# A change to a kernel

A Trainium2 kernel in raw Bass. Each change is traced through the code before it is run; then its result is given, and at the end why.

## The inputs

From the reference program:

~~~python
kernel_name = 'mk_metaformer_d1_conv_nchw512_r2_c18b30'
~~~

The reference program's inputs, by name, type and shape:

~~~text
x: float32 [8, 256, 32, 32]
L0_conv_qkv_w: float32 [768, 256, 1, 1]
L0_conv_agg_dw_w: float32 [768, 1, 5, 5]
L0_conv_agg_pw_w: float32 [768, 8, 1, 1]
L0_conv_proj_w: float32 [256, 512, 1, 1]
L0_conv_bn_gamma: float32 [256]
L0_conv_bn_beta: float32 [256]
L0_conv_bn_mean: float32 [256]
L0_conv_bn_var: float32 [256]
L0_ffn_router_w: float32 [11, 256]
L0_ffn_W1: float32 [6, 256, 341]
L0_ffn_b1: float32 [6, 341]
L0_ffn_W2: float32 [6, 341, 256]
L0_ffn_b2: float32 [6, 256]
~~~

## The kernel

This version passes the check below. Parts that the changes do not touch are left out, as marked.

~~~python
import numpy as np
from contextlib import ExitStack
import concourse.bass as bass
from concourse import mybir
F32 = mybir.dt.float32
F16 = mybir.dt.float16
U32 = mybir.dt.uint32
ALU = mybir.AluOpType
ACT = mybir.ActivationFunctionType
AX_X = mybir.AxisListType.X
P = 128
B, C, HH, WW = 8, 256, 32, 32
T = HH * WW
CT = C // P
QKV = 3 * C
QT = QKV // P
DIM = 8
TAPS = 5
E, F = 6, 341
FT = (E * F + P - 1) // P
NP_ = 11
CH = 512
NCH = T // CH
TT = T // P
HG = P // DIM
RD = P + HG
WB = 2
GB = 4
LAG = 3
X_SCALE, W_SCALE, G_SCALE = 256.0, 64.0, 16.0
LN_C_EPS, LN_T_EPS, ATT_EPS, BN_EPS = 1e-6, 1e-5, 1e-15, 1e-5
CENTER = (TAPS // 2) * TAPS + TAPS // 2
LAST_TAP = CENTER + 1
BASE_TAPS = [CENTER + TAPS, CENTER - TAPS, CENTER - 1, CENTER + 2 * TAPS, CENTER - 2 * TAPS, CENTER - 2]
PAIRS = (1, 2, 0)
def base_taps(s, m):
    return (0 if m in (2, 3) else len(BASE_TAPS)) if s == 0 else 3
def tap_order(s, pair):
    skip = BASE_TAPS[:base_taps(s, 2 * pair)] + [CENTER, LAST_TAP]
    return [CENTER] + [t for t in range(TAPS * TAPS) if t not in skip] + [LAST_TAP, None]
def tap_ops(s):
    return [(pair, tap, m) for pair in PAIRS for tap in tap_order(s, pair) for m in (2 * pair, 2 * pair + 1)]
def schedule():
    o = []
    waiting = []
    stream = [(s, f) for s in range(B) for f in range(NCH * FT)]
    todo = list(stream)
    given = set()
    def give(it):
        o.append(it)
        given.add(it)
    def second(k):
        s, n = stream[k]
        give(("second", s, n))
        if n % FT == FT - 1:
            give(("final", s, n // FT))
    def fill(k, s):
        for _ in range(k):
            if not todo or todo[0][0] > s:
                return
            i = len(stream) - len(todo)
            n = todo.pop(0)
            assert ("low", n[0], 1) in given
            give(("ffn",) + n)
            if i > 0:
                assert ("exp", stream[i - 1][0]) in given
                give(("gsplit",) + stream[i - 1])
            if i >= LAG:
                second(i - LAG)
    def based(items, n=1):
        for it in items:
            give(it)
            for b in waiting[:n]:
                give(b)
            del waiting[:n]
    def rest():
        for b in waiting:
            give(b)
        waiting.clear()
    def qkv(s, a, n=1):
        for m in (a, a + 1):
            based([("qkv", s, m, c) for c in range(NCH)], n)
            waiting.extend(("base", s, m, i) for i in range(base_taps(s, m)))
    def agg(s, a, n=1):
        based([("agg", s, m, c) for m in (a, a + 1) for c in range(NCH)], n)
    for j in range(-1, B + 2):
        d, c, a = 0 <= j < B, 1 <= j <= B, 0 <= j + 1 < B
        old, new = j - 2, j - 1
        n = 3 if j == 0 else 1
        if c:
            agg(new, 0)
            fill(1, old)
            for t in range(TT):
                based([("att", new, 1, t)])
                if t % 2:
                    fill(1, old)
            give(("scale", new, 1))
        if d:
            qkv(j, 0, n)
        if c:
            fill(1, old)
            based([("back", new, 1, ch, g) for ch in range(NCH) for g in range(2)])
            fill(1, old)
            based([("proj", new, ch, m) for ch in range(NCH) for m in range(CT)])
            give(("squares", new, 1))
            give(("sums", new, 1))
        if d:
            give(("relu_q", j))
            for t in range(TT):
                based([("tok", j, t)], n)
                if t % 2:
                    fill(1, old)
        if c:
            based([("stats", new, 1, 0)])
            give(("rnorm", new, 1))
            fill(2, old)
            based([("rbc", new, 1, ch) for ch in range(NCH)])
            give(("apply", new, 1))
            fill(2, old)
            give(("high", new, 1))
            give(("low", new, 1))
        if d:
            based([("kv", j, 0, g) for g in range(2)], n)
            give(("mask", j, 0))
        if c:
            based([("logits", new)])
        fill(NCH * FT, old)
        if a:
            give(("squares", j + 1, 0))
            give(("sums", j + 1, 0))
        if j == -1:
            give(("weights", 0))
        if c:
            give(("exp", new))
        fill(2, new)
        if a:
            based([("stats", j + 1, 0, i) for i in range(2)])
            give(("rnorm", j + 1, 0))
            fill(2, new)
            based([("rbc", j + 1, 0, ch) for ch in range(NCH)])
            give(("apply", j + 1, 0))
        if j == -1:
            give(("weights", 1))
        if d:
            for t in range(TT):
                based([("att", j, 0, t)], n)
                if t % 2:
                    fill(1, new)
            give(("scale", j, 0))
        if a:
            give(("high", j + 1, 0))
            give(("low", j + 1, 0))
        fill(2, new)
        if d:
            based([("back", j, 0, ch, g) for ch in range(NCH) for g in range(2)], n)
            rest()
            agg(j, 2)
            fill(1, new)
        if a:
            qkv(j + 1, 2)
            fill(1, new)
        if d:
            agg(j, 4)
            fill(1, new)
        if a:
            qkv(j + 1, 4)
            fill(1, new)
        if d:
            based([("kv", j, 1, g) for g in range(2)])
            give(("mask", j, 1))
        rest()
    k = len(stream)
    assert not todo
    give(("gsplit",) + stream[-1])
    for i in range(k - LAG, k):
        second(i)
    return o
ORDER = schedule()
BANKED = ("qkv", "agg", "kv", "stats", "rbc", "att", "back", "proj", "tok", "logits", "ffn")
FILL = {it: n for n, it in enumerate([it for it in ORDER if it[0] in BANKED])}
BASE_NO = {it[1:]: n + 1 for n, it in enumerate([it for it in ORDER if it[0] == "base"])}
def taps_before(s, pair):
    done = sum(len(tap_ops(i)) for i in range(s))
    return done + sum(2 * len(tap_order(s, p)) for p in PAIRS[:PAIRS.index(pair)])
def taps_done(s, pair):
    return taps_before(s, pair) + 2 * len(tap_order(s, pair))
def norm_before():
    runs = [(it[1], it[2]) for it in ORDER if it[0] == "squares"]
    return dict(zip(runs[1:], runs))
def sum_b_before():
    users, prev, table = {}, {}, {}
    for it in ORDER:
        if it[0] == "proj":
            prev, slots = dict(users), [it[3]]
        elif it[0] == "final":
            prev, slots = dict(users), range(CT)
        else:
            continue
        for m in slots:
            table[it[:2] + (it[2], m, it[0])] = prev.get(m)
            users[m] = (it[0], it[1], it[2])
    return table
NORM_BEFORE = norm_before()
SUM_B_BEFORE = sum_b_before()
def build(nc, x, w_qkv, w_dw, w_pw, w_proj, bn, bn_rows, w_router, w1, b1, w2, b2, parts, out):
    with ExitStack() as ctx:
        def sb(name, shape, dt=F32):
            return ctx.enter_context(nc.sbuf_tensor(name, shape, dt))
        def sem(name):
            return ctx.enter_context(nc.semaphore(name))
# ... lines 211 to 228 left out
        xa = sb("xa", [P, CT, T])
        nrm = sb("nrm", [P, CT, T])
        xh, xl = (sb(n, [P, CT, T], F16) for n in ("xh", "xl"))
        yrs = [sb(f"yr{i}", [P, CT, T]) for i in range(2)]
        ths, tls = ([sb(f"{n}{i}", [P, CT, T], F16) for i in range(2)] for n in ("th", "tl"))
        rb = sb("rb", [P, T])
        qkvs = sb("qkvs", [P, QT, T])
        dwo = sb("dwo", [P, QT, T])
        qr = sb("qr", [P, 2, T])
        kt = sb("kt", [P, TT, 2, P])
# ... lines 239 to 243 left out
        den = sb("den", [P, TT, 2, HG])
        sum_b = sb("sum_b", [P, 2, CH])
        hb = sb("hb", [P, GB, CH])
# ... lines 247 to 250 left out
        us = sb("us", [P, CT])
# ... lines 252 to 261 left out
        ewg = [sb(f"ewg{i}", [P, FT + E]) for i in range(2)]
# ... lines 263 to 267 left out
        dacc = ctx.enter_context(nc.psum_tensor("dacc", [P, 2, T], F32))
        acc = ctx.enter_context(nc.psum_tensor("acc", [P, CT, CH], F32))
        wbk = [ctx.enter_context(nc.psum_tensor(f"wbk{i}", [P, CH], F32)) for i in range(WB)]
# ... lines 271 to 274 left out
        x_loaded = sem("x_loaded")
# ... lines 276 to 292 left out
        bank_drained = sem("bank_drained")
        squared = [sem(f"squared{i}") for i in range(2)]
# ... lines 295 to 297 left out
        normed = [sem(f"normed{i}") for i in range(2)]
        high_made = [sem(f"high_made{i}") for i in range(2)]
        low_made = [sem(f"low_made{i}") for i in range(2)]
# ... lines 301 to 304 left out
        rden_made = [sem(f"rden_made{i}") for i in range(2)]
        att_scaled = [sem(f"att_scaled{i}") for i in range(2)]
        q_relued = sem("q_relued")
        y_made = sem("y_made")
        max_made = sem("max_made")
        exp_made = sem("exp_made")
        route = sem("route")
        g_high = sem("g_high")
        g_scaled = sem("g_scaled")
# ... lines 314 to 318 left out
        pool_gate = sem("pool_gate")
        dve_gate = sem("dve_gate")
        NB = CT * NCH
        ROUTE = 13
        block = ctx.enter_context(nc.Block())
        def drained(it):
            return FILL[it] + 1
        def clip(tap):
            dy, dx = tap // TAPS - TAPS // 2, tap % TAPS - TAPS // 2
            oy, iy, ny = max(0, -dy), max(0, dy), HH - abs(dy)
            ox, ix, nx = max(0, -dx), max(0, dx), WW - abs(dx)
            return (slice(oy, oy + ny), slice(ox, ox + nx)), (slice(iy, iy + ny), slice(ix, ix + nx))
        @block.sync
        def _(sp):
            sp.dma_start(wqr, w_qkv.rearrange("(k p) n -> p k n", p=P)).then_inc(wq_loaded, 16)
            sp.dma_start(xa[:], x[0].rearrange("(k p) n -> p k n", p=P)).then_inc(x_loaded, 16)
            sp.dma_start(w1r, w1.rearrange("(k p) n -> p k n", p=P)).then_inc(w1_loaded, 16)
            sp.dma_start(rws[:], w_router.rearrange("(k p) n -> p k n", p=P)).then_inc(w1_loaded, 16)
            sp.dma_start(bnc[:], bn).then_inc(bn_loaded, 16)
            for i in range(2):
                sp.dma_start(bnr[:, i, :], bn_rows[i:i + 1, :].to_broadcast([P, C])).then_inc(bn_loaded, 16)
            sp.dma_start(wp[:], w_proj.rearrange("(k p) n -> p k n", p=P)).then_inc(bn_loaded, 16)
            for i in range(2):
# ... lines 342 to 350 left out
            for i in range(2):
                sp.dma_start(yrs[i][:], x[i].rearrange("(k p) n -> p k n", p=P)).then_inc(yr_loaded, 16)
            for it in ORDER:
                if it[0] == "apply" and it[2] == 0 and it[1] + 1 < B:
                    s = it[1]
                    sp.wait_ge(normed[0], s * 2 + 2)
                    sp.dma_start(xa[:], x[s + 1].rearrange("(k p) n -> p k n", p=P)).then_inc(x_loaded, 16)
                elif it[0] == "final":
                    s, c = it[1:]
                    yr = yrs[s % 2]
                    sp.wait_ge(out_made, s * NB + (c + 1) * CT)
                    sp.dma_start(out[s, :, c * CH:(c + 1) * CH].rearrange("(k p) n -> p k n", p=P),
                                 yr[:, :, c * CH:(c + 1) * CH]).then_inc(out_stored, 16)
                    if c == NCH - 1 and s + 2 < B:
                        sp.wait_ge(out_stored, (s + 1) * (16 * NCH))
                        sp.dma_start(yr[:], x[s + 2].rearrange("(k p) n -> p k n", p=P)).then_inc(yr_loaded, 16)
            sp.wait_ge(out_stored, B * NCH * 16)
        @block.tensor
        def _(pe):
# ... lines 370 to 386 left out
            def split_product(dst, wh, wl, dh, dl, m, c):
                parts = [(w, d, k) for w, d in ((wh, dh), (wh, dl), (wl, dh)) for k in range(CT)]
                for i, (w, d, k) in enumerate(parts):
                    last = nc.tensor.matmul(dst, w[:, k, m * P:(m + 1) * P], d[:, k, c * CH:(c + 1) * CH],
                                            start=(i == 0), stop=(i == len(parts) - 1))
                return last
            def second(s, f):
                c, t = f // FT, f % FT
                pe.wait_ge(g_low, s * (NCH * FT) + (f + 1))
                for m in range(CT):
                    if t == 0 and s + c > 0:
                        pe.wait_ge(acc_drained, (s * NCH + c - 1) * CT + (m + 1))
                    for i, (w, d) in enumerate(((w2h, gh), (w2h, gl), (w2l, gh))):
                        last = nc.tensor.matmul(acc[:, m, :], w[:, t, m * P:(m + 1) * P], d[:, f % GB, :],
                                                start=(t == 0 and i == 0), stop=(t == FT - 1 and i == 2),
                                                skip_group_check=True)
                if t == FT - 1:
                    last.then_inc(summed_up, 1)
# ... lines 405 to 499 left out
        def _(act):
            act.wait_ge(consts_made, 1)
            def sum_b_free(it, m):
                prev = SUM_B_BEFORE[it[:2] + (it[2], m, it[0])]
                if prev:
                    act.wait_ge(y_made if prev[0] == "proj" else out_made, prev[1] * NB + prev[2] * CT + m + 1)
            for it in ORDER:
                what, s = it[:2]
                if what == "weights":
# ... lines 509 to 514 left out
                    else:
                        act.wait_ge(w1_centred, 4)
                        nc.scalar.activation(w1h[:], w1r, ACT.Copy, scale=W_SCALE).then_inc(w_high, 1)
                        act.wait_ge(w2_loaded, 32)
                        for i in range(2):
                            nc.scalar.activation(w2h[:, i * (FT // 2):(i + 1) * (FT // 2)], w2r[i], ACT.Copy,
                                                 scale=W_SCALE).then_inc(w_high, 1)
                    continue
                if what == "base":
# ... lines 524 to 526 left out
                    if i == 0:
                        if s == 0:
                            act.wait_ge(weights_ready, 1)
                        act.wait_ge(bank_drained, drained(("qkv", s, m, NCH - 1)))
                        (oy, ox), (iy, ix) = clip(BASE_TAPS[0])
                        d3 = dwo[:, m, :].rearrange("p (y x) -> p y x", x=WW)
                        ins = nc.scalar.activation(d3[:, oy, :], x3[:, iy, :], ACT.Copy, scale=w)
                    else:
                        if BASE_NO[s, m, i] > 2:
                            act.wait_ge(tap_added, BASE_NO[s, m, i] - 2)
                        ins = nc.scalar.activation(tapb[:, i % 2, :], qkvs[:, m, :], ACT.Copy, scale=w)
                    ins.then_inc(tap_scaled, 1)
                    continue
                if what == "high":
                    L = it[2]
                    for m in range(CT):
                        act.wait_ge(normed[L], s * 2 + (m + 1))
                        if L == 0:
                            nc.scalar.activation(xh[:, m, :], nrm[:, m, :], ACT.Copy).then_inc(high_made[0], 1)
                        else:
                            nc.scalar.activation(ths[s % 2][:, m, :], nrm[:, m, :], ACT.Copy,
                                                 accum_out=us[:, m:m + 1]).then_inc(high_made[1], 1)
                    continue
                if what == "gsplit":
                    f = it[2]
                    if f == 0:
                        act.wait_ge(route, s * ROUTE + ROUTE)
                    act.wait_ge(bank_drained, drained(("ffn", s, f)))
                    w = ewg[s % 2][:, f % FT:f % FT + 1]
                    nc.scalar.activation(gh[:, f % GB, :], hb[:, f % GB, :], ACT.Copy, scale=w).then_inc(g_high, 1)
                    continue
                if what == "squares":
                    L = it[2]
                    if L == 0:
                        act.wait_ge(x_loaded, s * 16 + 16)
                    else:
                        act.wait_ge(y_made, s * NB + NB)
                    if (s, L) in NORM_BEFORE:
                        ps, pL = NORM_BEFORE[s, L]
                        act.wait_ge(low_made[pL], ps * 2 + 2)
                    for m in range(CT):
                        nc.scalar.activation(nrm[:, m, :], (xa, yrs[s % 2])[L][:, m, :], ACT.Square
                                             ).then_inc(squared[L], 1)
                    continue
                if what == "relu_q":
                    act.wait_ge(bank_drained, drained(("qkv", s, 1, NCH - 1)))
                    for g in range(2):
                        nc.scalar.activation(qr[:, g, :], qkvs[:, g, :], ACT.Relu).then_inc(q_relued, 1)
                    continue
                if what == "exp":
                    act.wait_ge(max_made, s + 1)
                    nc.scalar.activation(ex[:, 0:NP_], lg[:, 0:NP_], ACT.Exp, bias=rt[:, 0:1],
                                         accum_out=rt[:, 1:2]).then_inc(exp_made, 1)
                    nc.scalar.activation(rt[:, 2:4], mx[:, 0:2], ACT.Exp, bias=rt[:, 0:1]).then_inc(exp_made, 1)
                    continue
                if what == "final":
                    c = it[2]
                    act.wait_ge(summed_up, s * NCH + (c + 1))
                    for m in range(CT):
                        sum_b_free(it, m)
# ... lines 587 to 592 left out
                n = FILL[it]
                act.wait_ge(bank_filled, n + 1)
                b = wbk[n % WB]
                if what == "qkv":
                    m, c = it[2:]
                    if c == 0 and m % 2 == 0 and s > 0:
                        act.wait_ge(taps, taps_done(s - 1, m // 2))
                        if m == 0:
                            act.wait_ge(q_relued, s * 2)
                    last = nc.scalar.activation(qkvs[:, m, c * CH:(c + 1) * CH], b[:], ACT.Copy,
                                                scale=1.0 / (X_SCALE * W_SCALE))
# ... lines 604 to 648 left out
        def _(pool):
            chain = [0]
            def after(ins):
                chain[0] += 1
                ins.then_inc(setup_pool, 1)
                pool.wait_ge(setup_pool, chain[0])
# ... lines 655 to 671 left out
            def norm_sums(s, L):
                src = (xa, yrs[s % 2])[L]
                if L == 0:
                    pool.wait_ge(x_loaded, s * 16 + 16)
                else:
                    pool.wait_ge(y_made, s * NB + NB)
                nc.gpsimd.tensor_tensor(rb[:, :], src[:, 0, :], src[:, 1, :], ALU.add).then_inc(summed[L], 1)
                pool.wait_ge(squared[L], s * 2 + 2)
                nc.gpsimd.tensor_tensor(nrm[:, 0, :], nrm[:, 0, :], nrm[:, 1, :], ALU.add).then_inc(summed[L], 1)
            def norm_scale(s, L):
                pool.wait_ge(bank_drained, drained(("stats", s, L, 1 - L)))
                m, q = st[L][:, 0, :], st[L][:, 1, :]
                nc.gpsimd.tensor_tensor(sv[L][:, 0, :], m, m, ALU.mult).then_inc(ln_chain[L], 1)
                pool.wait_ge(ln_chain[L], s * 4 + 1)
                nc.gpsimd.tensor_tensor(sv[L][:, 1, :], q, sv[L][:, 0, :], ALU.subtract).then_inc(ln_chain[L], 1)
                pool.wait_ge(ln_chain[L], s * 4 + 2)
                pool.sem_inc(pool_gate, 1)
                nc.gpsimd.tensor_scalar(sv[L][:, 2, :], sv[L][:, 1, :], 1.0, (LN_C_EPS, LN_T_EPS)[L], ALU.mult, ALU.add
                                        ).then_inc(ln_chain[L], 1)
                pool.wait_ge(ln_chain[L], s * 4 + 3)
                nc.gpsimd.tensor_tensor(sv[L][:, 3, :], sv[L][:, 2, :], mhalf[:], ALU.pow).then_inc(ln_chain[L], 1)
                pool.wait_ge(ln_chain[L], s * 4 + 4)
                nc.gpsimd.tensor_tensor(rb[:].rearrange("p (t n) -> p t n", n=P),
                                        ident[:].unsqueeze(1).to_broadcast([P, TT, P]),
                                        sv[L][:, 3, :].unsqueeze(2).to_broadcast([P, TT, P]),
                                        ALU.mult).then_inc(diag_made[L], 1)
            def norm_apply(s, L):
                src = (xa, yrs[s % 2])[L]
                pool.wait_ge(bank_drained, drained(("rbc", s, L, NCH - 1)))
                for m in range(CT):
                    nc.gpsimd.tensor_tensor(nrm[:, m, :], src[:, m, :], rb[:, :], ALU.mult).then_inc(normed[L], 1)
            def lows(s, L):
                high, low = ((xh, xl), (ths[s % 2], tls[s % 2]))[L]
                for m in range(CT):
                    pool.wait_ge(high_made[L], s * 2 + (m + 1))
                    nc.gpsimd.tensor_tensor(low[:, m, :], nrm[:, m, :], high[:, m, :], ALU.subtract
                                            ).then_inc(low_made[L], 1)
            def mask_kv(s, h):
                pool.wait_ge(bank_drained, drained(("kv", s, h, 1)))
                pool.sem_inc(pool_gate, 1)
                for g in range(2):
                    nc.gpsimd.tensor_tensor(kvm[:, g, 0:P], kvr[:, g, 0:P], blk[:], ALU.mult).then_inc(kvm_made[h], 1)
                    nc.gpsimd.tensor_scalar(kvm[:, g, P:RD], hm[:], kvr[:, g, P:P + 1], 0.0, ALU.mult, ALU.add
                                            ).then_inc(kvm_made[h], 1)
            def scale_att(s, h):
                for c in range(NCH):
                    pool.wait_ge(rden_made[h], s * 2 + (c + 1))
                    tl = slice(c * (CH // P), (c + 1) * (CH // P))
                    v = kt[:, tl].rearrange("p t g (h i) -> p (t g h) i", i=DIM)
                    r = den[:, tl].rearrange("p t g h -> p (t g h)").unsqueeze(2).to_broadcast([P, CH // P * 2 * HG, DIM])
                    nc.gpsimd.tensor_tensor(v, v, r, ALU.mult).then_inc(att_scaled[h], 1)
            for it in ORDER:
                what, s = it[:2]
                if what == "sums":
                    norm_sums(s, it[2])
                elif what == "base":
                    m, i = it[2:]
                    no = BASE_NO[s, m, i]
                    pool.wait_ge(tap_scaled, no)
                    d3 = dwo[:, m, :].rearrange("p (y x) -> p y x", x=WW)
                    if i == 0:
                        pool.sem_inc(pool_gate, 1)
                        ins = nc.gpsimd.memset(d3[:, HH - 1:HH, :], 0.0)
                    else:
                        pool.wait_ge(tap_added, no - 1)
                        (oy, ox), (iy, ix) = clip(BASE_TAPS[i])
                        t3 = tapb[:, i % 2, :].rearrange("p (y x) -> p y x", x=WW)
                        ins = nc.gpsimd.tensor_tensor(d3[:, oy, ox], d3[:, oy, ox], t3[:, iy, ix], ALU.add)
                    ins.then_inc(tap_added, 1)
                elif what == "low":
                    lows(s, it[2])
                elif what == "rnorm":
                    norm_scale(s, it[2])
                elif what == "apply":
                    norm_apply(s, it[2])
                elif what == "mask":
                    mask_kv(s, it[2])
                elif what == "scale":
                    scale_att(s, it[2])
                elif what == "proj":
                    c, m = it[2:]
                    if c == 0 and m == 0:
                        pool.wait_ge(yr_loaded, s * 16 + 16)
                    pool.wait_ge(bank_drained, drained(it))
                    v = yrs[s % 2][:, m, c * CH:(c + 1) * CH]
                    nc.gpsimd.tensor_tensor(v, v, sum_b[:, m, :], ALU.add).then_inc(y_made, 1)
                elif what == "final":
                    c = it[2]
                    for m in range(CT):
                        pool.wait_ge(acc_drained, s * NB + (c * CT + m + 1))
                        v = yrs[s % 2][:, m, c * CH:(c + 1) * CH]
                        nc.gpsimd.tensor_tensor(v, v, sum_b[:, m, :], ALU.add).then_inc(out_made, 1)
                elif what == "gsplit":
                    f = it[2]
                    no = s * (NCH * FT) + (f + 1)
                    pool.wait_ge(g_high, no)
                    pool.sem_inc(pool_gate, 1)
                    nc.gpsimd.tensor_scalar(hb[:, f % GB, :], hb[:, f % GB, :], ewg[s % 2][:, f % FT:f % FT + 1],
                                            0.0, ALU.mult, ALU.add).then_inc(g_scaled, 1)
                    pool.wait_ge(g_scaled, no)
                    nc.gpsimd.tensor_tensor(gl[:, f % GB, :], hb[:, f % GB, :], gh[:, f % GB, :], ALU.subtract
                                            ).then_inc(g_low, 1)
        @block.vector
        def _(dve):
            dve.wait_ge(q_means, 1)
            for k in range(CT):
                nc.vector.tensor_tensor(wqr[:, k, 0:CH], wqr[:, k, 0:CH], wbk[0][:], ALU.subtract).then_inc(q_centred, 1)
                nc.vector.tensor_tensor(wqr[:, k, CH:QKV], wqr[:, k, CH:QKV], wbk[1][:, 0:QKV - CH], ALU.subtract
                                        ).then_inc(q_centred, 1)
            dve.wait_ge(bn_loaded, 64)
            nc.vector.tensor_scalar(bnr[:, 1, :], bnr[:, 1, :], BN_EPS, None, ALU.add).then_inc(setup_dve, 1)
            nc.vector.tensor_scalar(bnc[:, 3, :], bnc[:, 3, :], BN_EPS, None, ALU.add).then_inc(setup_dve, 1)
            dve.wait_ge(q_high, 1)
            nc.vector.scalar_tensor_tensor(out=wql[:], in0=wqr, scalar=W_SCALE, in1=wqh[:],
                                           op0=ALU.mult, op1=ALU.subtract).then_inc(q_split, 1)
            dve.wait_ge(w1_means, 1)
            for k in range(CT):
# ... lines 789 to 795 left out
            dve.wait_ge(setup_dve, 4)
            nc.vector.tensor_tensor(bnr[:, 0, :], bnr[:, 0, :], bnr[:, 1, :], ALU.mult).then_inc(setup_dve, 1)
            nc.vector.tensor_tensor(bnc[:, 0, :], bnc[:, 0, :], bnc[:, 3, :], ALU.mult).then_inc(setup_dve, 1)
            dve.wait_ge(setup_dve, 6)
            nc.vector.tensor_tensor(bnc[:, 2, :], bnc[:, 2, :], bnc[:, 0, :], ALU.mult).then_inc(setup_dve, 1)
# ... lines 801 to 818 left out
            def rden_task(s, h, c):
                dve.wait_ge(bank_drained, drained(("att", s, h, (c + 1) * (CH // P) - 1)))
                tl = slice(c * (CH // P), (c + 1) * (CH // P))
                nc.vector.reciprocal(den[:, tl], den[:, tl]).then_inc(rden_made[h], 1)
            def max_task(s):
                dve.wait_ge(bank_drained, drained(("logits", s)))
                dve.sem_inc(dve_gate, 1)
                nc.vector.max(mx[:], lg[:]).then_inc(route, 1)
                dve.wait_ge(route, s * ROUTE + 1)
                dve.sem_inc(dve_gate, 1)
                nc.vector.max_index(ix[:], mx[:], lg[:]).then_inc(route, 1)
                nc.vector.tensor_scalar(rt[:, 0:1], mx[:, 0:1], -1.0, None, ALU.mult).then_inc(max_made, 1)
            def route_task(j):
                dve.wait_ge(exp_made, j * 2 + 2)
                nc.vector.reciprocal(rt[:, 4:5], rt[:, 1:2]).then_inc(route, 1)
                dve.wait_ge(route, j * ROUTE + 3)
                nc.vector.tensor_scalar(rt[:, 6:8], rt[:, 2:4], rt[:, 4:5], None, ALU.mult, ALU.add,
                                        accum_out=rt[:, 8:9]).then_inc(route, 1)
                nc.vector.tensor_copy(rt[:, 12:14], ix[:, 0:2]).then_inc(route, 1)
                dve.wait_ge(route, j * ROUTE + 5)
                nc.vector.reciprocal(rt[:, 9:10], rt[:, 8:9]).then_inc(route, 1)
                dve.wait_ge(route, j * ROUTE + 6)
                nc.vector.tensor_scalar(rt[:, 10:12], rt[:, 6:8], rt[:, 9:10], None, ALU.mult).then_inc(route, 1)
                dve.wait_ge(route, j * ROUTE + 7)
                for i in range(2):
                    ins = nc.vector.tensor_scalar(wsel[:, i, :], iota11[:], rt[:, 12 + i:13 + i], rt[:, 10 + i:11 + i],
                                                  ALU.is_equal, ALU.mult)
                ins.then_inc(route, 1)
                dve.wait_ge(route, j * ROUTE + 8)
                nc.vector.tensor_tensor(wsel[:, 0, :], wsel[:, 0, :], wsel[:, 1, :], ALU.add).then_inc(route, 1)
                dve.wait_ge(route, j * ROUTE + 9)
            def ew_task(j, par):
                nc.vector.tensor_tensor(ewt[:], pws[:], wsel[:, 0, :].unsqueeze(1).to_broadcast([P, FT + E, NP_]),
                                        ALU.mult).then_inc(ew_chain, 1)
                dve.wait_ge(ew_chain, j * 2 + 1)
                nc.vector.reduce_sum(ewr[:], ewt[:], axis=AX_X).then_inc(ew_chain, 1)
                dve.wait_ge(ew_chain, j * 2 + 2)
                nc.vector.scalar_tensor_tensor(out=ews[par][:], in0=ewr[:], scalar=1e-6, in1=ewr[:],
                                               op0=ALU.is_gt, op1=ALU.mult).then_inc(route, 1)
                dve.wait_ge(route, j * ROUTE + 10)
                nc.vector.tensor_tensor(obt[:], b2s[:], ews[par][:, FT:FT + E].unsqueeze(1).to_broadcast([P, CT, E]),
                                        ALU.mult).then_inc(route, 1)
                dve.wait_ge(route, j * ROUTE + 11)
                nc.vector.reduce_sum(obs[par][:], obt[:], axis=AX_X).then_inc(route, 1)
                dve.wait_ge(route, j * ROUTE + 12)
                nc.vector.tensor_scalar(ewg[par][:], ews[par][:], G_SCALE, None, ALU.mult).then_inc(route, 1)
            def small_task(what, s):
                if what[0] == "rden":
                    rden_task(s, what[1], what[2])
                elif what[0] == "max":
                    max_task(s)
                else:
                    route_task(s)
                    ew_task(s, s % 2)
            OF_LAST = {14: ("rden", 1, 0), 20: ("rden", 1, 1), 74: ("max",), 84: ("route",)}
            OF_THIS = {94: ("rden", 0, 0), 100: ("rden", 0, 1)}
            for s in range(B + 1):
                if s == B:
                    for n in sorted(OF_LAST):
                        small_task(OF_LAST[n], s - 1)
                    continue
                for n, (pair, tap, m) in enumerate(tap_ops(s)):
# ... lines 881 to 888 left out
                    if no > 1:
                        dve.wait_ge(taps, no - 1)
                    if tap is None:
                        ins = nc.vector.tensor_copy(o3[:, :, WW - 1:WW], a3[:, :, WW - 1:WW])
                    elif tap == CENTER:
                        w = dww[:, m, tap:tap + 1]
                        if base_taps(s, m):
                            dve.wait_ge(tap_added, BASE_NO[s, m, base_taps(s, m) - 1])
                            ins = nc.vector.scalar_tensor_tensor(out=dacc[:, m % 2, :], in0=qkvs[:, m, :], scalar=w,
                                                                 in1=dwo[:, m, :], op0=ALU.mult, op1=ALU.add)
                        else:
                            dve.wait_ge(bank_drained, drained(("qkv", s, m, NCH - 1)))
                            ins = nc.vector.tensor_scalar(dacc[:, m % 2, :], qkvs[:, m, :], w, None, ALU.mult)
                    else:
# ... lines 903 to 923 left out
def kernel(x, L0_conv_qkv_w, L0_conv_agg_dw_w, L0_conv_agg_pw_w, L0_conv_proj_w, L0_conv_bn_gamma, L0_conv_bn_beta,
# ... lines 925 to 927 left out
    def by_part(a):
        a = np.asarray(a)
        return a.reshape(C // DIM, 3, DIM, -1).transpose(1, 0, 2, 3).reshape(QKV, -1)
# ... lines 931 to 955 left out
    args = [nc.dram_tensor(n, a.shape, F32, kind="ExternalInput").ap() for n, a in arrays.items()]
    out = nc.dram_tensor("out", (B, C, T), F32, kind="ExternalOutput").ap()
# ... lines 958 to 961 left out
~~~

## The check

Each version is built for the chip and then run in the instruction-level simulator with its race detector on. The run must end, and the outputs must be finite and agree with the reference within bounds. A version can fail by a data race, a semaphore race, a deadlock, NaN or inf, wrong values, a read of memory that it has not written, or a refusal by the build. The simulator fills memory that was never written with NaN and refuses most reads of bytes that still belong to an earlier tile.

## Change 1, to the kernel above

~~~diff
--- before.py
+++ after.py
@@ -42,141 +42,181 @@
     return [(pair, tap, m) for pair in PAIRS for tap in tap_order(s, pair) for m in (2 * pair, 2 * pair + 1)]
 def schedule():
     o = []
+    given = set()
     waiting = []
     stream = [(s, f) for s in range(B) for f in range(NCH * FT)]
     todo = list(stream)
-    given = set()
-    def give(it):
-        o.append(it)
-        given.add(it)
+    def give(*items, n=1):
+        for it in items:
+            o.append(it)
+            given.add(it)
+            if it[0] in BANKED and n > 1:
+                base(n)
+    def base(n):
+        o.extend(waiting[:n])
+        del waiting[:n]
+    def rest():
+        base(len(waiting))
+    def add_base(s, a):
+        waiting.extend(("base", s, m, i) for m in (a, a + 1) for i in range(base_taps(s, m)))
     def second(k):
         s, n = stream[k]
         give(("second", s, n))
         if n % FT == FT - 1:
             give(("final", s, n // FT))
-    def fill(k, s):
+    def fill(k):
         for _ in range(k):
-            if not todo or todo[0][0] > s:
-                return
-            i = len(stream) - len(todo)
-            n = todo.pop(0)
-            assert ("low", n[0], 1) in given
-            give(("ffn",) + n)
-            if i > 0:
-                assert ("exp", stream[i - 1][0]) in given
-                give(("gsplit",) + stream[i - 1])
-            if i >= LAG:
-                second(i - LAG)
-    def based(items, n=1):
-        for it in items:
-            give(it)
-            for b in waiting[:n]:
-                give(b)
-            del waiting[:n]
-    def rest():
-        for b in waiting:
-            give(b)
-        waiting.clear()
-    def qkv(s, a, n=1):
-        for m in (a, a + 1):
-            based([("qkv", s, m, c) for c in range(NCH)], n)
-            waiting.extend(("base", s, m, i) for i in range(base_taps(s, m)))
-    def agg(s, a, n=1):
-        based([("agg", s, m, c) for m in (a, a + 1) for c in range(NCH)], n)
-    for j in range(-1, B + 2):
-        d, c, a = 0 <= j < B, 1 <= j <= B, 0 <= j + 1 < B
-        old, new = j - 2, j - 1
+            if todo and ("exp", todo[0][0]) in given:
+                i = len(stream) - len(todo)
+                give(("ffn",) + todo.pop(0))
+                if i > 0:
+                    give(("gsplit",) + stream[i - 1])
+                if i >= LAG:
+                    second(i - LAG)
+            base(1)
+    def left(s):
+        return sum(it[0] == s for it in todo)
+    def qkv(s, m):
+        return [("qkv", s, m, ch) for ch in range(NCH)]
+    def agg(s, m):
+        return [("agg", s, m, ch) for ch in range(NCH)]
+    def norm_in(s):
+        return [[("squares", s, 0, 0)], [("squares", s, 0, 1), ("sums", s, 0)],
+                [("stats", s, 0, 0)], [("stats", s, 0, 1), ("rnorm", s, 0)],
+                [("rbc", s, 0, 0), ("rbc", s, 0, 1)], [("apply", s, 0, 0)], [("apply", s, 0, 1)]]
+    def norm_out(s):
+        return [[("high", s, 0, 0)], [("low", s, 0, 0), ("high", s, 0, 1)], [("low", s, 0, 1)]]
+    give(("squares", 0, 0, 0), ("squares", 0, 0, 1), ("sums", 0, 0), ("weights", 0), ("stats", 0, 0, 0),
+         ("stats", 0, 0, 1), ("rnorm", 0, 0), ("rbc", 0, 0, 0), ("rbc", 0, 0, 1), ("apply", 0, 0, 0),
+         ("apply", 0, 0, 1), ("weights", 1), ("high", 0, 0, 0), ("low", 0, 0, 0), ("high", 0, 0, 1), ("low", 0, 0, 1))
+    give(*[it for m in range(2, QT) for it in qkv(0, m)])
+    add_base(0, 2)
+    add_base(0, 4)
+    for j in range(B + 1):
+        d, c, a, f = j < B, j >= 1, j + 1 < B, j + 2 < B
+        new, nxt = j - 1, j + 1
         n = 3 if j == 0 else 1
         if c:
-            agg(new, 0)
-            fill(1, old)
+            give(*agg(new, 0), *agg(new, 1))
+            if d:
+                add_base(j, 0)
+            fill(1)
             for t in range(TT):
-                based([("att", new, 1, t)])
-                if t % 2:
-                    fill(1, old)
-            give(("scale", new, 1))
+                give(("att", new, 1, t))
+                if t == 3:
+                    fill(1)
+                    give(("scale", new, 1, 0))
+            give(("scale", new, 1, 1))
+        if j == 0:
+            for group in norm_in(1)[:2]:
+                give(*group)
         if d:
-            qkv(j, 0, n)
+            give(*qkv(j, 0), *qkv(j, 1), n=n)
+            if j == 0:
+                add_base(0, 0)
+                for group in norm_in(1)[2:]:
+                    give(*group, n=n)
+        out = norm_out(nxt) if a else [[], [], []]
         if c:
-            fill(1, old)
-            based([("back", new, 1, ch, g) for ch in range(NCH) for g in range(2)])
-            fill(1, old)
-            based([("proj", new, ch, m) for ch in range(NCH) for m in range(CT)])
-            give(("squares", new, 1))
-            give(("sums", new, 1))
+            fill(2)
+            give(*[("back", new, 1, ch, g) for ch in range(NCH) for g in range(2)])
+            fill(1)
+            give(("proj", new, 0, 0), *out[0])
+            give(("proj", new, 0, 1))
+            give(("proj", new, 1, 0), *out[1])
+            give(("proj", new, 1, 1))
+        else:
+            give(*out[0], *out[1])
+        toks = [("tok", j, t) for t in range(TT)] if d else []
+        give(*toks[:2], n=n)
+        if c:
+            if not d:
+                fill(2)
+            give(*out[2], ("squares", new, 1, 0))
+            give(*toks[2:4])
+            give(("squares", new, 1, 1), ("sums", new, 1))
+            give(*toks[4:])
+        else:
+            give(*out[2], *toks[2:], n=n)
         if d:
-            give(("relu_q", j))
-            for t in range(TT):
-                based([("tok", j, t)], n)
-                if t % 2:
-                    fill(1, old)
+            give(("relu_q", j, 0))
+            give(("kv", j, 0, 0), ("kv", j, 0, 1), n=n)
+            give(("mask", j, 0), ("relu_q", j, 1))
         if c:
-            based([("stats", new, 1, 0)])
-            give(("rnorm", new, 1))
-            fill(2, old)
-            based([("rbc", new, 1, ch) for ch in range(NCH)])
-            give(("apply", new, 1))
-            fill(2, old)
-            give(("high", new, 1))
-            give(("low", new, 1))
+            fill(1)
+            give(("stats", new, 1, 0), ("rnorm", new, 1))
+            fill(1)
         if d:
-            based([("kv", j, 0, g) for g in range(2)], n)
-            give(("mask", j, 0))
+            give(*[("att", j, 0, t) for t in range(4)], n=n)
         if c:
-            based([("logits", new)])
-        fill(NCH * FT, old)
-        if a:
-            give(("squares", j + 1, 0))
-            give(("sums", j + 1, 0))
-        if j == -1:
-            give(("weights", 0))
+            fill(1 if d else 2)
+            give(("rbc", new, 1, 0), ("rbc", new, 1, 1), ("apply", new, 1, 0), ("apply", new, 1, 1))
+        if d:
+            give(("scale", j, 0, 0))
+            give(*[("att", j, 0, t) for t in range(4, TT)], n=n)
         if c:
+            give(("high", new, 1, 0))
+            fill(1 if d else 2)
+            give(("high", new, 1, 1))
+        if d:
+            give(("scale", j, 0, 1))
+        if c:
+            give(("low", new, 1, 0), ("low", new, 1, 1))
+            if a:
+                give(*qkv(nxt, 2))
+            give(("logits", new))
+        if d:
+            give(*[("back", j, 0, ch, g) for ch in range(NCH) for g in range(2)], n=n)
+        if c:
+            if a:
+                give(*qkv(nxt, 3))
+            else:
+                fill(1)
+            fill(left(new - 1) - 2)
             give(("exp", new))
-        fill(2, new)
-        if a:
-            based([("stats", j + 1, 0, i) for i in range(2)])
-            give(("rnorm", j + 1, 0))
-            fill(2, new)
-            based([("rbc", j + 1, 0, ch) for ch in range(NCH)])
-            give(("apply", j + 1, 0))
-        if j == -1:
-            give(("weights", 1))
+        rest() if j == 0 else None
         if d:
-            for t in range(TT):
-                based([("att", j, 0, t)], n)
-                if t % 2:
-                    fill(1, new)
-            give(("scale", j, 0))
-        if a:
-            give(("high", j + 1, 0))
-            give(("low", j + 1, 0))
-        fill(2, new)
+            give(*agg(j, 2), *agg(j, 3))
+            if a and c:
+                add_base(nxt, 2)
+        if j == 0:
+            give(*qkv(1, 2), *qkv(1, 3))
+            add_base(1, 2)
+        fill(2)
         if d:
-            based([("back", j, 0, ch, g) for ch in range(NCH) for g in range(2)], n)
-            rest()
-            agg(j, 2)
-            fill(1, new)
-        if a:
-            qkv(j + 1, 2)
-            fill(1, new)
-        if d:
-            agg(j, 4)
-            fill(1, new)
-        if a:
-            qkv(j + 1, 4)
-            fill(1, new)
-        if d:
-            based([("kv", j, 1, g) for g in range(2)])
+            for group in norm_in(j + 2) if f else [[]] * 4:
+                give(*group)
+                fill(1)
+            fill(1)
+            give(*agg(j, 4))
+            fill(1)
+            give(*agg(j, 5))
+            fill(1)
+            if a:
+                for m in (4, 5):
+                    for it in qkv(nxt, m):
+                        give(it)
+                        fill(1)
+                add_base(nxt, 4)
+            else:
+                fill(4)
+            give(("kv", j, 1, 0))
+            fill(2)
+            give(("kv", j, 1, 1))
+            fill(1)
             give(("mask", j, 1))
-        rest()
+            while left(new) > KEEP and new >= 0:
+                fill(1)
     k = len(stream)
-    assert not todo
+    fill(k)
+    rest()
     give(("gsplit",) + stream[-1])
     for i in range(k - LAG, k):
         second(i)
     return o
+KEEP = 9
+BANKED = ("qkv", "agg", "kv", "stats", "rbc", "att", "back", "proj", "tok", "logits", "ffn")
 ORDER = schedule()
-BANKED = ("qkv", "agg", "kv", "stats", "rbc", "att", "back", "proj", "tok", "logits", "ffn")
 FILL = {it: n for n, it in enumerate([it for it in ORDER if it[0] in BANKED])}
 BASE_NO = {it[1:]: n + 1 for n, it in enumerate([it for it in ORDER if it[0] == "base"])}
 def taps_before(s, pair):
@@ -185,7 +225,7 @@
 def taps_done(s, pair):
     return taps_before(s, pair) + 2 * len(tap_order(s, pair))
 def norm_before():
-    runs = [(it[1], it[2]) for it in ORDER if it[0] == "squares"]
+    runs = [(it[1], it[2]) for it in ORDER if it[0] == "squares" and it[3] == 0]
     return dict(zip(runs[1:], runs))
 def sum_b_before():
     users, prev, table = {}, {}, {}
@@ -351,7 +391,7 @@
             for i in range(2):
                 sp.dma_start(yrs[i][:], x[i].rearrange("(k p) n -> p k n", p=P)).then_inc(yr_loaded, 16)
             for it in ORDER:
-                if it[0] == "apply" and it[2] == 0 and it[1] + 1 < B:
+                if it[0] == "apply" and it[2:] == (0, CT - 1) and it[1] + 1 < B:
                     s = it[1]
                     sp.wait_ge(normed[0], s * 2 + 2)
                     sp.dma_start(xa[:], x[s + 1].rearrange("(k p) n -> p k n", p=P)).then_inc(x_loaded, 16)
@@ -538,14 +578,13 @@
                     ins.then_inc(tap_scaled, 1)
                     continue
                 if what == "high":
-                    L = it[2]
-                    for m in range(CT):
-                        act.wait_ge(normed[L], s * 2 + (m + 1))
-                        if L == 0:
-                            nc.scalar.activation(xh[:, m, :], nrm[:, m, :], ACT.Copy).then_inc(high_made[0], 1)
-                        else:
-                            nc.scalar.activation(ths[s % 2][:, m, :], nrm[:, m, :], ACT.Copy,
-                                                 accum_out=us[:, m:m + 1]).then_inc(high_made[1], 1)
+                    L, m = it[2:]
+                    act.wait_ge(normed[L], s * 2 + (m + 1))
+                    if L == 0:
+                        nc.scalar.activation(xh[:, m, :], nrm[:, m, :], ACT.Copy).then_inc(high_made[0], 1)
+                    else:
+                        nc.scalar.activation(ths[s % 2][:, m, :], nrm[:, m, :], ACT.Copy,
+                                             accum_out=us[:, m:m + 1]).then_inc(high_made[1], 1)
                     continue
                 if what == "gsplit":
                     f = it[2]
@@ -554,24 +593,25 @@
                     act.wait_ge(bank_drained, drained(("ffn", s, f)))
                     w = ewg[s % 2][:, f % FT:f % FT + 1]
                     nc.scalar.activation(gh[:, f % GB, :], hb[:, f % GB, :], ACT.Copy, scale=w).then_inc(g_high, 1)
+                    nc.scalar.activation(hb[:, f % GB, :], hb[:, f % GB, :], ACT.Copy, scale=w).then_inc(g_scaled, 1)
                     continue
                 if what == "squares":
-                    L = it[2]
-                    if L == 0:
-                        act.wait_ge(x_loaded, s * 16 + 16)
-                    else:
-                        act.wait_ge(y_made, s * NB + NB)
-                    if (s, L) in NORM_BEFORE:
-                        ps, pL = NORM_BEFORE[s, L]
-                        act.wait_ge(low_made[pL], ps * 2 + 2)
-                    for m in range(CT):
-                        nc.scalar.activation(nrm[:, m, :], (xa, yrs[s % 2])[L][:, m, :], ACT.Square
-                                             ).then_inc(squared[L], 1)
+                    L, m = it[2:]
+                    if m == 0:
+                        if L == 0:
+                            act.wait_ge(x_loaded, s * 16 + 16)
+                        else:
+                            act.wait_ge(y_made, s * NB + NB)
+                        if (s, L) in NORM_BEFORE:
+                            ps, pL = NORM_BEFORE[s, L]
+                            act.wait_ge(low_made[pL], ps * 2 + 2)
+                    nc.scalar.activation(nrm[:, m, :], (xa, yrs[s % 2])[L][:, m, :], ACT.Square
+                                         ).then_inc(squared[L], 1)
                     continue
                 if what == "relu_q":
-                    act.wait_ge(bank_drained, drained(("qkv", s, 1, NCH - 1)))
-                    for g in range(2):
-                        nc.scalar.activation(qr[:, g, :], qkvs[:, g, :], ACT.Relu).then_inc(q_relued, 1)
+                    g = it[2]
+                    act.wait_ge(bank_drained, drained(("qkv", s, g, NCH - 1)))
+                    nc.scalar.activation(qr[:, g, :], qkvs[:, g, :], ACT.Relu).then_inc(q_relued, 1)
                     continue
                 if what == "exp":
                     act.wait_ge(max_made, s + 1)
@@ -695,17 +735,15 @@
                                         ident[:].unsqueeze(1).to_broadcast([P, TT, P]),
                                         sv[L][:, 3, :].unsqueeze(2).to_broadcast([P, TT, P]),
                                         ALU.mult).then_inc(diag_made[L], 1)
-            def norm_apply(s, L):
+            def norm_apply(s, L, m):
                 src = (xa, yrs[s % 2])[L]
                 pool.wait_ge(bank_drained, drained(("rbc", s, L, NCH - 1)))
-                for m in range(CT):
-                    nc.gpsimd.tensor_tensor(nrm[:, m, :], src[:, m, :], rb[:, :], ALU.mult).then_inc(normed[L], 1)
-            def lows(s, L):
+                nc.gpsimd.tensor_tensor(nrm[:, m, :], src[:, m, :], rb[:, :], ALU.mult).then_inc(normed[L], 1)
+            def lows(s, L, m):
                 high, low = ((xh, xl), (ths[s % 2], tls[s % 2]))[L]
-                for m in range(CT):
-                    pool.wait_ge(high_made[L], s * 2 + (m + 1))
-                    nc.gpsimd.tensor_tensor(low[:, m, :], nrm[:, m, :], high[:, m, :], ALU.subtract
-                                            ).then_inc(low_made[L], 1)
+                pool.wait_ge(high_made[L], s * 2 + (m + 1))
+                nc.gpsimd.tensor_tensor(low[:, m, :], nrm[:, m, :], high[:, m, :], ALU.subtract
+                                        ).then_inc(low_made[L], 1)
             def mask_kv(s, h):
                 pool.wait_ge(bank_drained, drained(("kv", s, h, 1)))
                 pool.sem_inc(pool_gate, 1)
@@ -713,13 +751,12 @@
                     nc.gpsimd.tensor_tensor(kvm[:, g, 0:P], kvr[:, g, 0:P], blk[:], ALU.mult).then_inc(kvm_made[h], 1)
                     nc.gpsimd.tensor_scalar(kvm[:, g, P:RD], hm[:], kvr[:, g, P:P + 1], 0.0, ALU.mult, ALU.add
                                             ).then_inc(kvm_made[h], 1)
-            def scale_att(s, h):
-                for c in range(NCH):
-                    pool.wait_ge(rden_made[h], s * 2 + (c + 1))
-                    tl = slice(c * (CH // P), (c + 1) * (CH // P))
-                    v = kt[:, tl].rearrange("p t g (h i) -> p (t g h) i", i=DIM)
-                    r = den[:, tl].rearrange("p t g h -> p (t g h)").unsqueeze(2).to_broadcast([P, CH // P * 2 * HG, DIM])
-                    nc.gpsimd.tensor_tensor(v, v, r, ALU.mult).then_inc(att_scaled[h], 1)
+            def scale_att(s, h, c):
+                pool.wait_ge(rden_made[h], s * 2 + (c + 1))
+                tl = slice(c * (CH // P), (c + 1) * (CH // P))
+                v = kt[:, tl].rearrange("p t g (h i) -> p (t g h) i", i=DIM)
+                r = den[:, tl].rearrange("p t g h -> p (t g h)").unsqueeze(2).to_broadcast([P, CH // P * 2 * HG, DIM])
+                nc.gpsimd.tensor_tensor(v, v, r, ALU.mult).then_inc(att_scaled[h], 1)
             for it in ORDER:
                 what, s = it[:2]
                 if what == "sums":
@@ -739,15 +776,15 @@
                         ins = nc.gpsimd.tensor_tensor(d3[:, oy, ox], d3[:, oy, ox], t3[:, iy, ix], ALU.add)
                     ins.then_inc(tap_added, 1)
                 elif what == "low":
-                    lows(s, it[2])
+                    lows(s, *it[2:])
                 elif what == "rnorm":
                     norm_scale(s, it[2])
                 elif what == "apply":
-                    norm_apply(s, it[2])
+                    norm_apply(s, *it[2:])
                 elif what == "mask":
                     mask_kv(s, it[2])
                 elif what == "scale":
-                    scale_att(s, it[2])
+                    scale_att(s, *it[2:])
                 elif what == "proj":
                     c, m = it[2:]
                     if c == 0 and m == 0:
@@ -764,10 +801,6 @@
                 elif what == "gsplit":
                     f = it[2]
                     no = s * (NCH * FT) + (f + 1)
-                    pool.wait_ge(g_high, no)
-                    pool.sem_inc(pool_gate, 1)
-                    nc.gpsimd.tensor_scalar(hb[:, f % GB, :], hb[:, f % GB, :], ewg[s % 2][:, f % FT:f % FT + 1],
-                                            0.0, ALU.mult, ALU.add).then_inc(g_scaled, 1)
                     pool.wait_ge(g_scaled, no)
                     nc.gpsimd.tensor_tensor(gl[:, f % GB, :], hb[:, f % GB, :], gh[:, f % GB, :], ALU.subtract
                                             ).then_inc(g_low, 1)
@@ -870,8 +903,8 @@
                 else:
                     route_task(s)
                     ew_task(s, s % 2)
-            OF_LAST = {14: ("rden", 1, 0), 20: ("rden", 1, 1), 74: ("max",), 84: ("route",)}
-            OF_THIS = {94: ("rden", 0, 0), 100: ("rden", 0, 1)}
+            OF_LAST = {10: ("rden", 1, 0), 14: ("rden", 1, 1), 68: ("max",), 76: ("route",)}
+            OF_THIS = {56: ("rden", 0, 0), 64: ("rden", 0, 1)}
             for s in range(B + 1):
                 if s == B:
                     for n in sorted(OF_LAST):
~~~

### Trace

Step 1. The hunks in order.
- `schedule()`: rewritten. `give` may pop `waiting` bases; `fill(k)` runs `base(1)` on each trip; `add_base` queues base items. squares/high/low/apply gain an m, scale a chunk, relu_q a group. `KEEP = 9` is new, and `BANKED` moves above `ORDER`.
- `norm_before`: counts only items with `it[3] == 0`.
- SP: the xa reload fires on `apply` with `(0, CT - 1)`.
- ACT high, squares, relu_q: one m or g per item; nrm, xh, ths, us, qr.
- ACT gsplit: a second activation scales hb in place and increments `g_scaled`.
- Pool apply, low, scale: one part per item. Pool gsplit loses its `g_high` wait, its gate and its `tensor_scalar`.
- DVE `OF_LAST`/`OF_THIS`: new op numbers 10, 14, 68, 76, 56, 64.

Step 2. Names at build. `give` reads `BANKED` and the while loop reads `KEEP`; both are assigned before `ORDER = schedule()`. `FILL` keys such as `("stats", s, L, 1 - L)` are all given: norm_in gives stats 0 and 1, and L=1 gives stats 0. This closes.

Step 3. gsplit. Does Pool read gh before it is written, now that `g_high` is not waited? ACT writes gh, then hb with `.then_inc(g_scaled, 1)`. The Trainium skill's PSUM page calls the ScalarE queue strict FIFO, and the second activation is behind the first. Pool's `pool.wait_ge(g_scaled, no)` therefore follows both on that queue. Both operands are SBUF and legal for ACT. `g_scaled` has ACT as its one incrementer, and `g_low` still comes from Pool's subtraction. The hb refill is in lines left out. No fault follows from the printed part.

Step 4. nrm and xa. Is nrm overwritten while still in use? The run order is (0,0), (1,0), (2,0), (0,1), (3,0), and so on. For (0,1), `act.wait_ge(low_made[pL], ps * 2 + 2)` has ps=2, pL=0 and waits for 6. low(2,0,1) is in `out[2]`, just before ("squares", 0, 1, 0). The xa reload for s waits `normed[0]` at s*2+2, which is both parts. This closes.

relu_q(j, g) waits only for its qkv drain; can back(j-1,1) still be writing qr? back(j-1,1) stands earlier in ORDER, and ACT's banked path begins with `act.wait_ge(bank_filled, n + 1)` for items between the two, such as qkv and proj drains where ACT does them. The qkv drain is printed; the others are left out, so nothing more is claimed here.

Step 6. DVE numbers. For s>0 each pair has 1+20+2=23 taps, 46 ops; pairs 1, 2, 0 start at 0, 46 and 92. rden(s,0) at 56 and 64 comes before max at 68, and in ORDER att(j,0) and both scale(j,0) come before logits(new). Pair 2 at op 46 needs qkv(j,4) and (j,5), given at the end of round j-1. qkv(j+1,2) before logits needs pair 1 of j, ended at op 45. No cycle shows here.

Step 7. Base items. On ACT, base i=0 executes `act.wait_ge(bank_drained, drained(("qkv", s, m, NCH - 1)))`. The qkv bank is drained on ACT itself, by `last = nc.scalar.activation(qkvs[:, m, c * CH:(c + 1) * CH], b[:], ACT.Copy,`. So base(s,m,0) has to follow qkv(s,m,1) in ORDER. The old `qkv` helper extended `waiting` only after giving the items. The new code runs `add_base(j, 0)` right after agg, before `give(*qkv(j, 0), *qkv(j, 1), n=n)`, with `fill(1)` twice between them (after add_base and at t == 3). Is it always protected by at least two older bases in the FIFO?

Step 8. Round j=0. `add_base(0, 4)` queues 6+6=12 and `add_base(0, 2)` none. The four qkv(0,0..1) items with n=3 pop 12, all of m 4 and 5, whose qkv came in the preface. `add_base(0, 0)` follows its qkv; the list is already empty at `rest()`. Then qkv(1,2..3) and `add_base(1, 2)` queue 6. fill(2), seven norm_in groups, 1, 1, 1 and four qkv trips make 16 pops, which leaves it empty. `add_base(1, 4)` queues 6, fill(2) and fill(1) pop 3. The while loop does not run, as new=-1. Three remain.

Step 9. Round j=1. `add_base(1, 0)` makes 9: three of m=5, then six of m=0 and 1. The two fills before qkv(1,0) pop two of m=5. This round is safe. Further fills before exp: 2, 1, 1, 1, 1, 1. That totals 2+7=9 if every one of those runs.

Step 10. Recount of those: `fill(2)`, `fill(1)` around back; `fill(1)` before stats, `fill(1)` after rnorm; `fill(1 if d else 2)` before rbc; `fill(1 if d else 2)` after high. That is 2+1+1+1+1+1=7, and with the first two, 9. `fill(left(new - 1) - 2)` is fill(-2), no trip. `waiting` is empty at exp(0).

Step 11. Rest of j=1. `add_base(2, 2)` queues 6. fill(2), seven groups (f holds, 3 < 8), 1, 1, 1 and four trips are 16 pops, so the list is empty when `add_base(2, 4)` queues 6. fill(2) and fill(1) pop 3. All fills since exp(0) number 16+3=19, each consuming one ffn of sample 0, so left(0) = 32-19 = 13. `while left(new) > KEEP and new >= 0` runs four times, 13 to 9, popping the last 3 bases. Nothing remains.

Step 12. Round j=2. After agg(1,0) and agg(1,1), `add_base(2, 0)` queues (2,0,0) first. The next `fill(1)` ends in `base(1)` and puts ("base", 2, 0, 0) into ORDER. qkv(2,0,0) and (2,0,1) come only after eight att items. ACT reaches this base item, takes the i == 0 branch and waits for `bank_drained` to reach the count of qkv(2,0,1). That count includes a drain that ACT issues later in its own stream. The wait can never be met: that drain stands behind it on ACT, PE cannot help, and Pool stalls on `tap_scaled`. Lines 524 to 526 are left out, but the wait and the draining activation are printed.

Step 13. Weighing. The gsplit change and the nrm/xa waits hold as far as printed. Step 12 is fixed by the emitted order and independent of timing; no certain earlier failure was found in rounds 0 and 1. The forecast is that ACT blocks on its own later drain at the start of round 2 and the run deadlocks.

Verdict before the run: it deadlocks (chance of passing: 4 in 100).

### Result

The version deadlocked.

~~~text
DeadlockException: Deadlock detected!
simulate(): machine quiescent with 64 timeline(s) still parked — deadlock:
  core 0 I-10545: parked on SemWait { wait: SyncWait { sync_type: semaphore, id: 138, ant_name: Some("tap_scaled"), wait_mode: sem_ge_imm, wait_value: Some(55), wait_reg: None }, receive_overhead_ns: 8 }
  core 0 I-12458: parked on SemWait { wait: SyncWait { sync_type: semaphore, id: 122, ant_name: Some("bank_drained"), wait_mode: sem_ge_imm, wait_value: Some(168), wait_reg: None }, receive_overhead_ns: 7 }
  core 0 I-1273: parked on SemWait { wait: SyncWait { sync_type: semaphore, id: 122, ant_name: Some("bank_drained"), wait_mode: sem_ge_imm, wait_value: Some(165), wait_reg: None }, receive_overhead_ns: 29 }
[cut]
~~~

## Trying a fix

Step 12 found it: `tap_scaled` 55 is Pool's wait for ("base", 2, 0, 0). `bank_drained` 168 fits DVE's rden(1,1,0), 165 likely PE; ACT's own wait, for 175, is cut. The repair queues these bases after their qkv items; every other `add_base` call already complies.

~~~diff
--- before.py
+++ after.py
@@ -99,6 +99,4 @@
         if c:
             give(*agg(new, 0), *agg(new, 1))
-            if d:
-                add_base(j, 0)
             fill(1)
             for t in range(TT):
@@ -113,6 +111,6 @@
         if d:
             give(*qkv(j, 0), *qkv(j, 1), n=n)
+            add_base(j, 0)
             if j == 0:
-                add_base(0, 0)
                 for group in norm_in(1)[2:]:
                     give(*group, n=n)
~~~

Every base item now follows its qkv drain. Round 1 holds one older base plus six, and the seven later `fill` trips empty the list before exp; later rounds need six of the seven. All therefore precede agg(j,0), and bases of m 4 and 5 still precede scale(j,0,0). The FIFO numbering follows ORDER. The remaining risk is a buffer wait in left-out lines that the new order no longer covers after round 1; passing is likely. Chance of passing: 77 in 100.

The patched version passed the check.

The patched version passed: the order of `add_base(j, 0)` was the fault, and no second fault showed in the check. It was not run on a chip. The patch cures the order and keeps the rest of the change. It gives up only the two early trips that could emit these bases among agg and att; the other printed `add_base` calls need no mending. The message names no engine: the wait for 168 matches the printed one in `rden_task`, while giving 165 to PE rests on left-out lines.

## Why change 1 failed

An in-order stream cannot wait on an increment that it makes itself later. This comes from the code: ACT meets `act.wait_ge(bank_drained, drained(("qkv", s, m, NCH - 1)))`, and the drain it names is ACT's own activation into `qkvs`. The earlier `qkv` helper extended `waiting` only after giving the qkv items, so such a base could not come first. In round 1 three older bases hid the wrong order. A chip would hang too (not run).

The trace in hindsight. The forecast of a deadlock was right. Step 12 decided it, and the counts of steps 8 to 11 hold.

A side remark in step 5 is false. It says "items between the two, such as qkv and proj drains": qkv(j,0) and qkv(j,1) are given before back(j-1,1), so the banked items between it and relu_q(j, 0) are proj and tok, with ffn from round 2 on, and kv as well before relu_q(j, 1).

Steps 3 and 5 leave hb refills and other drains to left-out lines. Step 12 leans on the left-out `bank_drained` increment, which the message and the run support. The patched version keeps the gsplit and relu_q changes and passes, so the simulator settles those doubts for itself, not for the chip.

To carry over. When a rewritten schedule queues deferred items, check that each is emitted after the item whose completion it waits for on the same engine (queueing it after that item is enough), and run the queue by hand past the first rounds, since older entries can hide the wrong order until the queue is empty.
